# A change to a kernel

A Trainium2 kernel in raw Bass. Each change is traced through the code before it is run; then its result is given, and at the end why.

## The inputs

The reference program's inputs, by name, type and shape:

~~~text
L0_attn_x: float32 [8, 256, 256]
L0_attn_Wq: float32 [256, 256]
L0_attn_bq: float32 [256]
L0_attn_Wk: float32 [64, 256]
L0_attn_bk: float32 [64]
L0_attn_Wv: float32 [64, 256]
L0_attn_bv: float32 [64]
L0_attn_Wo: float32 [256, 256]
L0_attn_bo: float32 [256]
L0_attn_q_gain: float32 [16]
L0_ffn_router_w: float32 [8, 256]
L0_ffn_gate_w: float32 [8, 512, 256]
L0_ffn_up_w: float32 [8, 512, 256]
L0_ffn_down_w: float32 [8, 256, 512]
~~~

## The kernel

This version passes the check below. Parts that the changes do not touch are left out, as marked.

~~~python
from contextlib import ExitStack
import numpy as np
import concourse.bass as bass
from concourse import mybir
F32, F16, BF16 = (mybir.dt.float32, mybir.dt.float16, mybir.dt.bfloat16)
I32 = mybir.dt.int32
ALU, ACT, AX = (mybir.AluOpType, mybir.ActivationFunctionType, mybir.AxisListType)
P = 128
B, S, D = (8, 256, 256)
H, KVH = (16, 4)
HD = D // H
E, I = (8, 512)
# ... lines 13 to 15 left out
NT = B * S // P
BT = 4
NB = NT // BT
BLK = BT * P
KD = D // P
KI = I // P
QKVW = D + 2 * KVH * HD
QK = H + KVH
# ... lines 24 to 44 left out
NEW = [min(j for j, u in enumerate(UNITS) if u[2] == e) for e in range(E)]
BEGIN = {(a, b): min(j for j, u in enumerate(UNITS) if u[:2] == (a, b)) for a in (0, 1) for b in range(NB)}
END = {(a, b): max(j for j, u in enumerate(UNITS) if u[:2] == (a, b)) for a in (0, 1) for b in range(NB)}
PREP = [-99, 0, 12, 24, 36, 47, 58, 69, 82]
PER = 9
BATCH = 4 * PER
FIRST = 138
ITEM = [FIRST + PER * i for i in range(NI)]
def by_tile(first, second, even, odd):
    slots = [first, second]
    for t in range(2, NT, 2):
        slots += [FIRST + BATCH * (t // 2 - 2) + even, FIRST + BATCH * (t // 2 - 2) + odd]
    return slots
ATP = by_tile(108, 114, 16, 33)
ATT = [s - 4 for s in ATP]
QKVP = by_tile(110, 116, 21, BATCH + 3)
QTP = by_tile(118, 124, 30, BATCH + 12)
KTP = by_tile(118, 124, 32, BATCH + 12)
QTP2 = by_tile(125, 136, BATCH + 12, BATCH + 33)
MAXP, MAXS = ([], [])
for t_ in range(NT):
    a_ = FIRST + BATCH * (t_ // 2 - 1)
    MAXP += [(t_, j) for j in range(4 if t_ % 2 else 2)]
# ... lines 68 to 74 stand in the diff
def due(bases, s, off=0):
    return [i for i, b in enumerate(bases) if b + off == s]
def before(bases, s, off=0):
    return sum(b + off < s for b in bases) - 1
class Lane:
    def __init__(self, sem, labels, done=0):
        self.sem, self.labels = (sem, labels)
        self.per = len(labels)
        self.credit = (5 + done) * self.per
    def at(self, n, label):
        return (self.sem, self.per * (n + 5) + self.labels.index(label) + 1)
def build(nc, d):
    with ExitStack() as ctx:
        def sb(name, shape, dt):
            return ctx.enter_context(nc.sbuf_tensor(name, shape, dt))
        def sem(name):
            return ctx.enter_context(nc.semaphore(name))
        X = sb('X', [P, NT, D], F32)
        W = sb('W', [P, E, 2, 3, W3], F16)
        room = sb('room', [P, 3 * W3], F32)
        QKT = sb('QKT', [P, 2, 2, H // 2 + KVH, P], F16)
        RAW = (room[:, :].rearrange('p (j w) -> p j w', j=3), QKT[:, :, :, :, :].rearrange('p a b c q -> p (a b c q)').bitcast(F32).rearrange('p (j w) -> p j w', j=3))
        WQR = RAW[0][:, 0, 0:KD * QKVW].rearrange('p (k c) -> p k c', k=KD)
# ... lines 98 to 107 left out
        VEF, RSF = (sb('VEF', [P, BT], F32), sb('RSF', [P, BT], F32))
# ... lines 109 to 116 left out
        MXW, MAW, PEW = (sb(c, [P, 3], F32) for c in ('MXW', 'MAW', 'PEW'))
        SCW = sb('SCW', [P, 2, 3], F32)
        MX0, MT0 = (sb('MX0', [P, 3], F32), sb('MT0', [1, 3], F32))
# ... lines 120 to 124 left out
        RW = sb('RW', [P, KD, E], F32)
# ... lines 126 to 138 left out
        MH = sb('MH', [P, QK], F32)
# ... lines 140 to 161 left out
        YB = ctx.enter_context(nc.psum_tensor('YB', [P, BLK], F32))
        S0, S1, S2 = (ctx.enter_context(nc.psum_tensor(f'S{c}', [P, BLK], F32)) for c in '012')
        TAIL = (YB, S0, S1, S2)
        s_x = [sem(f's_x{i}') for i in range(5)]
        s_w = [[sem(f's_w{r}{j}') for j in range(3)] for r in range(2)]
        s_rw, s_aw, s_wq = (sem('s_rw'), sem('s_aw'), sem('s_wq'))
        s_i1, s_i2, s_ag, s_st = (sem('s_i1'), sem('s_i2'), sem('s_ag'), sem('s_st'))
        N_AW = 8
        L = {}
        later = ('p_w', 'v_mx', 'v_wr', 'v_sc')
        for name, labels in [
                ('p_w0', 'wt0 wb0 wt1 wb1 wt2 wb2'), ('v_m0', 'mx0 mx1 mx2'), ('v_s0', 'wr0 cl0 pe0 rc0 tsc sc0 wr1 cl1 pe1 rc1 gu sc1 wr2 cl2 pe2 rc2 cf sc2'),
                ('p_gu', 'g u'), ('p_y', 'y'), ('p_w', 'wt wb'), ('p_lg', 'lg'), ('p_ft', 'tp'), ('p_at', 'tp'), ('p_qt', 'q'), ('p_kt', 'k'), ('p_q2', 'q'), ('p_mx', 'ab'), ('p_qk', 'qkv'), ('p_s0', 'a0 b1 c1'), ('p_sc', 'b a c'), ('p_pv', 'pv'), ('p_op', 'tp mm'),
                ('a_t', 'tanh'), ('a_h', 'hi'), ('a_w', 'hi0 hi1 hi2 sc2'), ('a_wq', 'hi'), ('a_fx', 'xh'), ('a_fc', 'xs'), ('a_ac', 'xt'), ('a_qc', 'q'), ('a_kc', 'k'), ('a_q2', 'q'), ('a_rx', 'ex'), ('a_ax', 'xh'), ('a_e', 'b a c'), ('a_ph', 'b a c'), ('a_qh', 'qhi khi0 khi1'), ('a_ot', 'ot'),
                ('v_t', 't'), ('v_h', 'h'), ('v_y', 'y'), ('v_mx', 'mx0 mx1 mx2'), ('v_wr', 'wr dg'), ('v_sc', 'cl pe rc tsc gu cf sc'), ('v_lo', 'lo0 lo1'), ('v_wq', 'cl pe rc qs sc lo'),
                ('v_fst', 'stats'), ('v_fag', 'aggr'), ('v_fep', 'eps'), ('v_fx', 'xn'), ('v_ls', 'ls mx sub'), ('v_rp', 'sum rc p eq gt'), ('v_wt', 'cum wt'), ('v_wb', 'wtc'), ('v_wc', 'wc'),
                ('v_al', 'stats aggr eps'), ('v_ax', 'xn'), ('v_qb', 'qb'), ('v_ss', 'ss ms'), ('v_rb', 'rb1 rb0 r'), ('v_qn', 'qn'), ('v_ql', 'qlo klo'), ('v_mp', 'a b'), ('v_mm', 'm1 m2'), ('v_pv', 'rc rd ob'), ('v_op', 'ad'),
                ('g_lo', 'lo'), ('g_w', 'lo2'), ('g_frs', 'rs'), ('g_fl', 'xl'), ('g_rk', 'eq b bp'), ('g_ars', 'rs'), ('g_al', 'xl'), ('g_bo', 'bo'), ('g_sq', 'sq'), ('g_rr', 'rr sg'), ('g_qz', 'z'), ('g_ra', 'ra'), ('g_v', 'v1 r1 v2 r2 v3'), ('g_mk', 'a c'), ('g_pl', 'b a c'), ('g_rw', 'b1 r1 b2 r2 b3')]:
# ... lines 180 to 194 left out
        def logits(r):
            return (S1 if r < 3 else S2)[:, 0:BT * 3 * E]
# ... lines 197 to 200 left out
        def s0_read(eng, s):
# ... lines 202 to 204 left out
            eng.wait_ge(*L['a_fc'].at(before(FTP[:3 * BT], s), 'xs'))
            eng.wait_ge(*L['v_pv'].at(before(ITEM, s, 7), 'rd'))
        def s1_read(eng, s):
            eng.wait_ge(*L['a_e'].at(before(ITEM, s), 'b'))
            eng.wait_ge(*L['v_mp'].at(before(MAXS, s), 'b'))
            eng.wait_ge(*L['a_ac'].at(before(ATP, s), 'xt'))
# ... lines 211 to 213 left out
            if s <= PREP[E] + 7:
                e = before(PREP[:E], s, 7)
                eng.wait_ge(*(L['v_sc'].at(e, 'cl') if e else L['v_s0'].at(0, 'cl0')))
            else:
                eng.wait_ge(*L['v_wq'].at(0, 'cl'))
        def s2_read(eng, s):
# ... lines 220 to 224 left out
            eng.wait_ge(*L['a_fc'].at(before(FTP, s), 'xs'))
            eng.wait_ge(*L['v_pv'].at(before(ITEM, s, 7), 'rd'))
            eng.wait_ge(*L['v_ls'].at(before(ROUTE, s), 'ls'))
        def pe_gu(eng, k):
# ... lines 229 to 233 left out
            for jj, bank in ((0, GB[k % 2]), (1, UB[k % 2])):
                if m == 0 and NEW[e] == j:
                    eng.wait_ge(*L['a_w'].at(e, f'hi{jj}'))
                for q, (wl, xl, kk) in enumerate(((0, 0, 0), (0, 1, 0), (0, 0, 1), (0, 1, 1), (1, 0, 0), (1, 0, 1))):
                    if m == 0 and NEW[e] == j and q == 4:
                        eng.wait_ge(*L['v_lo'].at(e, f'lo{jj}'))
                    mm = eng.matmul(bank[:, :], W[:, e, wl, jj, kk * I + m * P:kk * I + (m + 1) * P], flat(XS16[:, b % 2, xl, kk, :, :], 'cq'), start=q == 0, stop=q == 5)
                mm.then_inc(L['p_gu'].sem, 1)
        def pe_y(eng, k, bank=None, ks=range(KI)):
            j, m = divmod(k, 4)
            e = UNITS[j][2]
            if bank is None:
                bank = YB
                eng.wait_ge(*L['v_y'].at(k - 1, 'y'))
            elif ks[0] == 0:
                eng.wait_ge(*L['v_y'].at(NK - 5, 'y'))
            out = bank[:, 0:D]
            if m == 0 and NEW[e] == j:
                eng.wait_ge(*L['a_w'].at(e, 'hi2'))
                eng.wait_ge(*L['g_w'].at(e, 'lo2'))
            for kk in ks:
                for hl, wl in ((0, 0), (0, 1), (1, 0)):
                    if m == 0 and wl == 0:
                        eng.wait_ge(*L['g_lo' if hl else 'a_h'].at(4 * j + kk, 'lo' if hl else 'hi'))
                    mm = eng.matmul(out, HS[:, j % 2, hl, kk, m * P:(m + 1) * P], W[:, e, wl, 2, kk * D:(kk + 1) * D], start=kk + hl + wl == 0, stop=kk == KI - 1 and hl == 1)
            if ks[-1] == KI - 1:
                mm.then_inc(L['p_y'].sem, 1)
        def pe_wt(eng, e, s):
            s1_read(eng, s)
            eng.wait_ge(*L['v_mx'].at(e, 'mx2' if e < E else 'mx0'))
            eng.transpose(S1[0:3, 0:P], MXW[:, :], ident[:, :]).then_inc(L['p_w'].sem, 1)
        def pe_wb(eng, e):
            eng.wait_ge(*L['v_wr'].at(e, 'dg'))
            eng.matmul(S1[:, P:P + 3], ones3[:, :], DGW[:, :], start=True, stop=True).then_inc(L['p_w'].sem, 1)
# ... lines 268 to 285 stand in the diff
                    mm = eng.matmul(logits(r)[:, c * 3 * E:(c + 1) * 3 * E], XS16[:, r % 2, hl, kk, c, :], flat(RWB[:, kk, :, :], 'se'), start=q == 0, stop=q == 3)
            mm.then_inc(L['p_lg'].sem, 1)
        def pe_ftp(eng, f, s):
            if f < 3 * BT:
                s0_read(eng, s)
            if f < 2 * BT or (f >= 3 * BT and f % 2 == 0):
                s2_read(eng, s)
            if f < 2 * BT:
                eng.wait_ge(*L['a_fc'].at(f - 2, 'xs'))
            if f == 0:
                eng.wait_ge(s_i2, 1)
            eng.wait_ge(*L['a_fx'].at(f, 'xh'))
            eng.wait_ge(*L['g_fl'].at(f, 'xl'))
            xf = xf_of(f)
            for q in range(2 * KD):
                mm = eng.transpose(turned(f).bitcast(F16)[:, q * P:(q + 1) * P], xf[:, q // KD, q % KD * P:(q % KD + 1) * P], ident16[:, :])
            mm.then_inc(L['p_ft'].sem, 1)
        def pe_atp(eng, t, s):
            s1_read(eng, s)
            eng.wait_ge(*L['a_ax'].at(t, 'xh'))
            eng.wait_ge(*L['g_al'].at(t, 'xl'))
            for q in range(2 * KD):
                mm = eng.transpose(S1[:, :].bitcast(F16)[:, q * P:(q + 1) * P], XA16[:, q // KD, q % KD * P:(q % KD + 1) * P], ident16[:, :])
            mm.then_inc(L['p_at'].sem, 1)
        def pe_qkv(eng, t, s):
# ... lines 311 to 313 left out
            eng.wait_ge(*L['a_ac'].at(t, 'xt'))
# ... lines 315 to 320 left out
        def pe_qtp(eng, t, s):
# ... lines 322 to 324 left out
            bank = S1 if t % 2 else S2
            for q in range(H // 2):
                mm = eng.transpose(bank[:, :].bitcast(F16)[:, q * P:(q + 1) * P], flat(QS[:, t % 2, 2 * q:2 * q + 2, :, :], 'hsc'), ident16[:, :])
# ... lines 328 to 336 left out
        def pe_max(eng, n, s):
# ... lines 338 to 346 left out
            if t % 2 == 0:
                for q in range(4):
                    kv = 2 * j + q // 2
                    for h, bank in ((0, S0), (1, S1)):
                        eng.matmul(bank[:, q * P:(q + 1) * P], QT1[rows(h), 2 * kv + q % 2, :], keys[rows(h), 0, kv, :], start=q == 0, stop=False, skip_group_check=True, tile_position=(64 * h, 0))
                for bank in (S0, S1):
                    mm = eng.matmul(bank[:, :].rearrange('p (g k) -> p g k', g=G), ident16[:, :], MB[:, :].unsqueeze(1).broadcast_to([P, G, P]), start=False, stop=True, skip_group_check=True)
            else:
                for q in range(2):
                    for h, bank in ((0, S0), (1, S1)):
                        eng.matmul(bank[:, q * 2 * P:(q + 1) * 2 * P], QT1[rows(h), 2 * j + q, :], keys[rows(h), :, j, :], start=q == 0, stop=False, skip_group_check=True, tile_position=(64 * h, 0))
                for bank in (S0, S1):
                    mm = eng.matmul(bank[:, :].rearrange('p (a b) -> p a b', a=2)[:, :, P:2 * P], ident16[:, :], MB[:, :].unsqueeze(1).broadcast_to([P, 2, P]), start=False, stop=True, skip_group_check=True)
# ... lines 360 to 366 left out
        def pe_scores(eng, i, s):
# ... lines 368 to 374 left out
            def part(bank, kt, qt, h):
                r = slice(64 * h, 64 * h + 64)
                return eng.matmul(bank[:, h * 2 * P:(h + 1) * 2 * P], qk[r, kt, H // 2 + kv, :], qk[r, qt, 2 * kv:2 * kv + 2, :], start=(bank is S0) == (h == 0), stop=False, skip_group_check=True, tile_position=(64 * h, 0))
            part(S0, 0, 0, 0).then_inc(L['p_s0'].sem, 1)
            part(S1, 0, 1, 1).then_inc(L['p_s0'].sem, 1)
            part(S2, 1, 1, 1).then_inc(L['p_s0'].sem, 1)
            eng.wait_ge(*L['p_s0'].at(i, 'b1'))
            part(S1, 0, 1, 0).then_inc(lane.sem, 1)
# ... lines 383 to 386 left out
        def pe_pv(eng, i, s):
            bank = (S0, S0, S1, S2)[i % 4]
# ... lines 389 to 393 left out
            for qt in range(2):
                for g in range(G):
                    o = bank[:, (qt * G + g) * VW:(qt * G + g + 1) * VW]
                    terms = [(0, 0)] if qt == 0 else [(1, 0), (2, 1)]
                    q = 0
                    for blk, kt in terms:
                        for ph in (PH, PL):
                            mm = eng.matmul(o, ph[:, blk, g // 2 + g % 2 * 2, :], VS[:, b % 3, kt, kv, :], start=q == 0, stop=q == 2 * len(terms) - 1)
                            q += 1
            mm.then_inc(L['p_pv'].sem, 1)
        def pe_op_tp(eng, t, s):
            s2_read(eng, s)
            eng.wait_ge(*L['v_pv'].at(4 * (t // 2) + 3, 'ob'))
            o = flat(OB[:, t // 2 % 2, t % 2, :, :], 'hc')
            for k in range(KD):
                mm = eng.transpose(S2[:, k * P:(k + 1) * P], o[:, k * P:(k + 1) * P], ident[:, :])
            mm.then_inc(L['p_op'].sem, 1)
        def pe_op_mm(eng, t):
            eng.wait_ge(*L['a_ot'].at(t, 'ot'))
            for k in range(KD):
                mm = eng.matmul(S2[:, D:2 * D], OT[:, k, :], WO[:, k, :], start=k == 0, stop=k == KD - 1)
            mm.then_inc(L['p_op'].sem, 1)
        def pe_slot(eng, s):
            if s % 2 == 0:
# ... lines 418 to 426 stand in the diff
            for e in due(PREP, s, 7):
                pe_wb(eng, e)
            for i in due(ITEM, s):
                pe_scores(eng, i, s)
            for i in due(ITEM, s, 7):
                pe_pv(eng, i, s)
            for t in due(QKVP, s):
                pe_qkv(eng, t, s)
            for t in due(QTP2, s):
                pe_qtp2(eng, t, s)
            for t in due(ATP, s):
                pe_atp(eng, t, s)
            for n in due(MAXS, s):
                pe_max(eng, n, s)
            for t in due(QTP, s):
                pe_qtp(eng, t, s)
            for t in due(KTP, s):
                pe_ktp(eng, t, s)
            for t in due(OUTP, s):
# ... lines 446 to 448 left out
            for f in due(FTP, s):
# ... lines 450 to 452 left out
        def act_tanh(eng, k):
            j, m = divmod(k, 4)
            e = UNITS[j][2]
            if m == 0 and NEW[e] == j:
                eng.wait_ge(*(L['v_sc'] if e else L['v_s0']).at(e, 'tsc'))
# ... lines 458 to 468 left out
        def act_w(eng, e, j):
            raw = RAW[e % 2]
            eng.wait_ge(*(L['v_sc'].at(e, 'sc') if e else L['v_s0'].at(0, f'sc{j}')))
# ... lines 472 to 474 left out
        def act_w2(eng, e):
            raw = RAW[e % 2]
# ... lines 477 to 480 left out
        def act_fx(eng, f):
            eng.wait_ge(*L['v_fx'].at(f, 'xn'))
            xf_freed(eng, f)
            eng.activation(xf_of(f)[:, 0, :], xn_of(f), ACT.Copy).then_inc(L['a_fx'].sem, 1)
        def act_fc(eng, f):
            r, c = divmod(f, BT)
            if r > 1:
                eng.wait_ge(*L['p_gu'].at(4 * END[(r - 2) // NB, (r - 2) % NB] + 3, 'u'))
                eng.wait_ge(*L['p_lg'].at(r - 2, 'lg'))
            eng.wait_ge(*L['p_ft'].at(f if f < 3 * BT else f | 1, 'tp'))
            eng.activation(XS16[:, r % 2, :, :, c, :].rearrange('p h k q -> p (h k) q'), turned(f).bitcast(F16).rearrange('p (a q) -> p a q', q=P), ACT.Copy).then_inc(L['a_fc'].sem, 1)
        def act_ac(eng, t):
            eng.wait_ge(*L['p_at'].at(t, 'tp'))
            eng.wait_ge(*L['p_qk'].at(t - 1, 'qkv'))
            eng.activation(flat(XTA[:, :, :, :], 'hkq'), S1[:, :].bitcast(F16)[:, 0:2 * D], ACT.Copy).then_inc(L['a_ac'].sem, 1)
        def act_qc(eng, t):
# ... lines 497 to 499 left out
            eng.activation(flat(QT1[:, :, :], 'cq'), (S1 if t % 2 else S2)[:, :].bitcast(F16), ACT.Copy).then_inc(L['a_qc'].sem, 1)
# ... lines 501 to 517 left out
        def act_ax(eng, t):
            eng.wait_ge(*L['v_ax'].at(t, 'xn'))
# ... lines 520 to 533 left out
        def act_exp(eng, i, c):
            blk, bank = {'a': (0, S0), 'b': (1, S1), 'c': (2, S2)}[c]
            if c == 'b':
                if i:
                    eng.wait_ge(*L['g_pl'].at(i - 1, 'c'))
                else:
                    eng.wait_ge(*L['v_wq'].at(0, 'lo'))
                    eng.wait_ge(*L['g_w'].at(E - 2, 'lo2'))
                    eng.wait_ge(s_ag, 7)
            eng.wait_ge(*L['p_sc'].at(i, c))
            eng.activation(flat(P32[:, blk, :, :], 'gk'), bank[:, :], ACT.Exp, scale=ESC[:, 0:1]).then_inc(L['a_e'].sem, 1)
        def act_ph(eng, i, c):
            blk = 'abc'.index(c)
            if c == 'b':
                eng.wait_ge(*L['p_pv'].at(i - 1, 'pv'))
                eng.wait_ge(*L['a_e'].at(i, 'b'))
            else:
                eng.wait_ge(*L['g_mk'].at(i, c))
            eng.activation(flat(PH[:, blk, :, :], 'gk'), flat(P32[:, blk, :, :], 'gk'), ACT.Copy).then_inc(L['a_ph'].sem, 1)
        def act_ot(eng, t):
            eng.wait_ge(*L['p_op'].at(t, 'tp'))
# ... lines 555 to 565 stand in the diff
                if e < E:
                    act_w(eng, e, 0)
                else:
                    act_wq(eng)
            for e in due(PREP, s, 10):
                if e < E:
                    act_w(eng, e, 1)
            for e in due(PREP, s, 11):
                if e < E:
                    act_w(eng, e, 2)
                    act_w2(eng, e)
            for i in due(ITEM, s, 1):
                act_exp(eng, i, 'b')
                act_exp(eng, i, 'a')
            for i in due(ITEM, s, 2):
                act_exp(eng, i, 'c')
                act_ph(eng, i, 'b')
            for i in due(ITEM, s, 3):
                act_ph(eng, i, 'a')
            for i in due(ITEM, s, 4):
                act_ph(eng, i, 'c')
            for t in due(ATT, s, 2):
                act_ax(eng, t)
            for t in due(ATP, s, 1):
                act_ac(eng, t)
            for t in due(QKVP, s, 6):
                act_qh(eng, t)
            for t in due(QTP2, s, 1):
                act_q2(eng, t)
            for t in due(QTP, s, 1):
# ... lines 596 to 603 stand in the diff
                act_fx(eng, f)
            for r in due(ROUTE, s, 1):
                act_rx(eng, r)
        def dve_t(eng, k):
            eng.wait_ge(*L['a_t'].at(k, 'tanh'))
            eng.scalar_tensor_tensor(TS[:, k % 3, :], TS[:, k % 3, :], 1.0, GB[k % 2][:, :], ALU.add, ALU.mult).then_inc(L['v_t'].sem, 1)
        def dve_h(eng, k):
            eng.wait_ge(*L['p_gu'].at(k, 'u'))
            eng.wait_ge(*L['v_t'].at(k, 't'))
            eng.scalar_tensor_tensor(TS[:, k % 3, :], TS[:, k % 3, :], H_C, UB[k % 2][:, :], ALU.mult, ALU.mult).then_inc(L['v_h'].sem, 1)
        def dve_y(eng, k, bank=None):
            j, m = divmod(k, 4)
            a, b, e = UNITS[j]
            eng.wait_ge(*L['p_y'].at(k, 'y'))
            if m == 0:
                if j < BY_EXPERT:
                    eng.wait_ge(*L['v_wc'].at(j, 'wc'))
                else:
                    eng.wait_ge(*L['v_wb'].at(NB * a + b - 2, 'wtc'))
            eng.wait_ge(*L['v_y'].at(k - 4, 'y'))
            if a and BEGIN[a, b] == j:
                eng.wait_ge(*L['v_op'].at(b * BT + m, 'ad'))
            y = (YB if bank is None else bank)[:, 0:D]
            x = X[:, b * BT + m, :]
            eng.scalar_tensor_tensor(x, y, WTC[:, b, m, e:e + 1], x, ALU.mult, ALU.add).then_inc(L['v_y'].sem, 1)
        def dve_wc(eng, j):
            _, b, e = UNITS[j]
            eng.wait_ge(*L['v_wt'].at(b, 'wt'))
            eng.wait_ge(*(L['v_sc'] if e else L['v_s0']).at(e, 'cf'))
            eng.tensor_tensor(WTC[:, b, :, e], WT[:, b, :, e], CF[:, e:e + 1].broadcast_to([P, BT]), ALU.mult).then_inc(L['v_wc'].sem, 1)
        def dve_mx(eng, e, j):
            if e < E:
                eng.wait_ge(s_w[e % 2][j], 16 * (e // 2 + 1))
                raw = RAW[e % 2][:, j, :]
# ... lines 638 to 642 left out
            eng.tensor_reduce(MXW[:, j:j + 1], raw, AX.XY if e == E else AX.X, ALU.max, apply_absolute_value=True).then_inc(L['v_mx'].sem, 1)
        def dve_wr(eng, e):
            eng.wait_ge(*L['p_w'].at(e, 'wt'))
            eng.tensor_reduce(MTW[:, :], S1[0:3, 0:P], AX.X, ALU.max).then_inc(L['v_wr'].sem, 1)
# ... lines 647 to 650 left out
        def dve_scale(eng, e):
            lane = L['v_sc']
            eng.wait_ge(*L['p_w'].at(e, 'wb'))
            eng.tensor_scalar(MAW[:, :], S1[:, P:P + 3], 1e-30, None, ALU.max).then_inc(lane.sem, 1)
            eng.wait_ge(*lane.at(e, 'cl'))
            eng.tensor_scalar(PEW[:, :].bitcast(I32), MAW[:, :].bitcast(I32), 2139095040, None, ALU.bitwise_and).then_inc(lane.sem, 1)
# ... lines 657 to 659 left out
            eng.tensor_scalar(TSC[:, e, :], PEW[:, 0:1], TANH_C, None, ALU.mult).then_inc(lane.sem, 1)
            eng.tensor_tensor(GUD[:, :], PEW[:, 0:1], PEW[:, 1:2], ALU.mult).then_inc(lane.sem, 1)
            eng.wait_ge(*lane.at(e, 'gu'))
            eng.tensor_scalar(CF[:, e:e + 1], GUD[:, :], PEW[:, 2:3], CF_C, ALU.mult, ALU.mult).then_inc(lane.sem, 1)
            eng.wait_ge(*lane.at(e, 'rc'))
            eng.tensor_scalar(SCW[:, e % 2, :], SCW[:, e % 2, :], 2.0 ** WTOP, None, ALU.mult).then_inc(lane.sem, 1)
        def dve_scale_q(eng):
            lane = L['v_wq']
            eng.wait_ge(*L['p_w'].at(E, 'wb'))
            eng.tensor_scalar(MAW[:, 0:1], S1[:, P:P + 1], 1e-30, None, ALU.max).then_inc(lane.sem, 1)
            eng.wait_ge(*lane.at(0, 'cl'))
            eng.tensor_scalar(PEW[:, 0:1].bitcast(I32), MAW[:, 0:1].bitcast(I32), 2139095040, None, ALU.bitwise_and).then_inc(lane.sem, 1)
            eng.wait_ge(*lane.at(0, 'pe'))
            eng.wait_ge(*L['a_w'].at(E - 2, 'sc2'))
            eng.reciprocal(SCW[:, 0, 0:1], PEW[:, 0:1]).then_inc(lane.sem, 1)
            eng.tensor_scalar(QSC[:, :], PEW[:, 0:1], Q_C, None, ALU.mult).then_inc(lane.sem, 1)
            eng.wait_ge(*lane.at(0, 'rc'))
            eng.tensor_scalar(SCW[:, 0, 0:1], SCW[:, 0, 0:1], 2.0 ** WTOP, None, ALU.mult).then_inc(lane.sem, 1)
        def dve_mx0(eng, j):
            eng.wait_ge(s_w[0][j], 16)
# ... lines 680 to 691 stand in the diff
            eng.reciprocal(SCW[:, 0, c], PEW[:, c]).then_inc(lane.sem, 1)
            if j == 0:
                eng.tensor_scalar(TSC[:, 0, :], PEW[:, 0:1], TANH_C, None, ALU.mult).then_inc(lane.sem, 1)
            elif j == 1:
                eng.tensor_tensor(GUD[:, :], PEW[:, 0:1], PEW[:, 1:2], ALU.mult).then_inc(lane.sem, 1)
            else:
                eng.tensor_scalar(CF[:, 0:1], GUD[:, :], PEW[:, 2:3], CF_C, ALU.mult, ALU.mult).then_inc(lane.sem, 1)
            eng.wait_ge(*lane.at(0, f'rc{j}'))
            eng.tensor_scalar(SCW[:, 0, c], SCW[:, 0, c], 2.0 ** WTOP, None, ALU.mult).then_inc(lane.sem, 1)
        def dve_lo(eng, e, j):
            eng.wait_ge(*L['a_w'].at(e, f'hi{j}'))
            eng.scalar_tensor_tensor(W[:, e, 1, j, :], RAW[e % 2][:, j, :], SCW[:, e % 2, j:j + 1], W[:, e, 0, j, :], ALU.mult, ALU.subtract).then_inc(L['v_lo'].sem, 1)
        def dve_lo_q(eng):
            eng.wait_ge(*L['a_wq'].at(0, 'hi'))
            eng.scalar_tensor_tensor(WQ16[:, 1, :, :], WQR, SCW[:, 0, 0:1], WQ16[:, 0, :, :], ALU.mult, ALU.subtract).then_inc(L['v_wq'].sem, 1)
        def dve_f_stats(eng, f):
            t, c = (f % NT, f % BT)
            if f < NT:
                eng.wait_ge(s_x[0 if f < 2 else f // BT + 1], 16)
            else:
                eng.wait_ge(*L['v_op'].at(t, 'ad'))
            eng.bn_stats(STF[:, c, :], X[:, t, :]).then_inc(L['v_fst'].sem, 1)
# ... lines 714 to 717 left out
        def dve_f_eps(eng, f):
            c = f % BT
            eng.wait_ge(*L['v_fag'].at(f, 'aggr'))
            eng.tensor_scalar(VEF[:, c:c + 1], MVF[:, c, 1:2], LN_EPS, XS ** (-2), ALU.add, ALU.mult).then_inc(L['v_fep'].sem, 1)
        def dve_f_xn(eng, f):
            c = f % BT
            eng.wait_ge(*L['g_frs'].at(f, 'rs'))
# ... lines 725 to 727 left out
            eng.tensor_scalar(xn_of(f), X[:, f % NT, :], MVF[:, c, 0:1], RSF[:, c:c + 1], ALU.subtract, ALU.mult).then_inc(L['v_fx'].sem, 1)
        def dve_r1(eng, r):
# ... lines 730 to 732 left out
            eng.tensor_reduce(LG[:, :, :], logits(r).rearrange('p (t s e) -> p t e s', t=BT, s=3), AX.X, ALU.add).then_inc(lane.sem, 1)
            eng.wait_ge(*lane.at(r, 'ls'))
            eng.tensor_reduce(LMX[:, :], LG[:, :, :], AX.X, ALU.max).then_inc(lane.sem, 1)
            eng.wait_ge(*lane.at(r, 'mx'))
            eng.tensor_tensor(LG[:, :, :], LG[:, :, :], LMX[:, :].unsqueeze(2).broadcast_to([P, BT, E]), ALU.subtract).then_inc(lane.sem, 1)
        def dve_r2(eng, r):
            lane = L['v_rp']
            eng.wait_ge(*L['a_rx'].at(r, 'ex'))
            eng.tensor_reduce(ES[:, :], EXR[:, :, :], AX.X, ALU.add).then_inc(lane.sem, 1)
# ... lines 742 to 750 left out
        def dve_r3(eng, r):
            b = r % NB
            eng.wait_ge(*L['g_rk'].at(r, 'bp'))
            eng.tensor_reduce(CUM[:, :, :], EQ[:, :, :, :], AX.X, ALU.add).then_inc(L['v_wt'].sem, 1)
# ... lines 755 to 760 left out
        def dve_a_stats(eng, t):
            lane = L['v_al']
            eng.wait_ge(*L['v_y'].at(4 * END[0, t // BT] + t % BT, 'y'))
            eng.bn_stats(STA[:, :], X[:, t, :]).then_inc(lane.sem, 1)
# ... lines 765 to 768 left out
        def dve_a_xn(eng, t):
# ... lines 770 to 772 left out
            eng.tensor_scalar(XNA[:, :], X[:, t, :], MVA[:, 0:1], RSA[:, 0:1], ALU.subtract, ALU.mult).then_inc(L['v_ax'].sem, 1)
# ... lines 774 to 780 left out
        def dve_ss(eng, t):
            eng.wait_ge(*L['g_sq'].at(t, 'sq'))
            eng.tensor_reduce(SS[:, :], SQ[:, :].rearrange('p (h c) -> p h c', c=HD), AX.X, ALU.add).then_inc(L['v_ss'].sem, 1)
# ... lines 784 to 806 left out
        def dve_max(eng, n):
# ... lines 808 to 811 left out
            for h, bank in ((0, S0), (1, S1)):
                if t % 2 == 0:
                    x, out = (bank[:, :].rearrange('p (a g k) -> p a g k', a=2, g=2), MXN[:, 2 * j:2 * j + 2, :, h])
                else:
                    x, out = (bank[:, :].rearrange('p (g k) -> p g k', g=2), MXN[:, j, :, h])
                eng.tensor_reduce(out, x, AX.X, ALU.max, negate=True).then_inc(L['v_mp'].sem, 1)
# ... lines 818 to 825 left out
        def dve_pv(eng, i):
            lane = L['v_pv']
            o = (S0, S0, S1, S2)[i % 4][:, 0:2 * G * VW].rearrange('p (g c) -> p g c', c=VW)
            eng.wait_ge(*L['p_pv'].at(i, 'pv'))
            eng.reciprocal(RC[:, :], o[:, :, VW - 1]).then_inc(lane.sem, 1)
            eng.tensor_reduce(RD[:, :, :], o[:, :, 0:3 * HD].rearrange('p g (s c) -> p g c s', s=3), AX.X, ALU.add).then_inc(lane.sem, 1)
# ... lines 832 to 834 left out
        def dve_op(eng, t):
            eng.wait_ge(*L['p_op'].at(t, 'mm'))
            eng.wait_ge(*L['g_bo'].at(t, 'bo'))
            x = X[:, t, :]
            eng.tensor_tensor(x, S2[:, D:2 * D], x, ALU.add).then_inc(L['v_op'].sem, 1)
        def dve_constants(eng):
            eng.wait_ge(s_aw, 16 * N_AW)
            lane = s_ag
            eng.tensor_reduce(GM[:, :], GN[:, :], AX.X, ALU.max, apply_absolute_value=True).then_inc(lane, 1)
# ... lines 844 to 853 left out
        def dve_slot(eng, s):
# ... lines 855 to 888 left out
            for e in due(PREP, s, 2):
                if e < E:
                    dve_mx(eng, e, 1)
            for e in due(PREP, s, 4):
                if e < E:
                    dve_mx(eng, e, 2)
            for e in due(PREP, s, 6):
                dve_wr(eng, e)
            for e in due(PREP, s, 8):
                if e < E:
                    dve_scale(eng, e)
                else:
                    dve_scale_q(eng)
            for e in due(PREP, s, 10):
                if e < E:
                    dve_lo(eng, e, 0)
                else:
                    dve_lo_q(eng)
            for e in due(PREP, s, 12):
# ... lines 908 to 915 stand in the diff
                dve_f_stats(eng, f)
                dve_f_aggr(eng, f)
                dve_f_eps(eng, f)
            for f in due(TILE, s, 1):
                dve_f_xn(eng, f)
            for r in due(ROUTE, s, 1):
                dve_r1(eng, r)
            for r in due(ROUTE, s, 2):
                dve_r2(eng, r)
            for r in due(ROUTE, s, 5):
                dve_r3(eng, r)
            if s == 60:
                dve_constants(eng)
        def pool_lo(eng, k):
            j, m = divmod(k, 4)
            eng.wait_ge(*L['a_h'].at(k, 'hi'))
            eng.tensor_tensor(HS[:, j % 2, 1, m, :], TS[:, k % 3, :], HS[:, j % 2, 0, m, :], ALU.subtract).then_inc(L['g_lo'].sem, 1)
        def pool_w(eng, e):
            eng.wait_ge(*L['a_w'].at(e, 'sc2'))
            eng.tensor_tensor(W[:, e, 1, 2, :], RAW[e % 2][:, 2, :], W[:, e, 0, 2, :], ALU.subtract).then_inc(L['g_w'].sem, 1)
        def pool_f_rs(eng, f):
            c = f % BT
            eng.wait_ge(*L['v_fep'].at(f, 'eps'))
            eng.tensor_tensor(RSF[:, c:c + 1], VEF[:, c:c + 1], MH[:, 0:1], ALU.pow).then_inc(L['g_frs'].sem, 1)
# ... lines 940 to 951 left out
        def pool_a_rs(eng, t):
            eng.wait_ge(*L['v_al'].at(t, 'eps'))
            eng.tensor_tensor(RSA[:, :], VEA[:, :], MH[:, 0:1], ALU.pow).then_inc(L['g_ars'].sem, 1)
# ... lines 955 to 957 left out
        def pool_bo(eng, t):
            eng.wait_ge(*L['v_ax'].at(t, 'xn'))
            if t == 0:
                eng.wait_ge(s_aw, 16 * N_AW)
            x = X[:, t, :]
# ... lines 963 to 972 left out
        def pool_rr(eng, t):
            eng.wait_ge(*L['v_ss'].at(t, 'ms'))
            eng.wait_ge(*L['v_qn'].at(t - 1, 'qn'))
            eng.tensor_tensor(RR[:, :], MS[:, :], MH[:, :], ALU.pow).then_inc(L['g_rr'].sem, 1)
# ... lines 977 to 1002 left out
            eng.wait_ge(*L['a_e'].at(i, c))
            eng.affine_select(out=P32[:, blk, :, :], in_=P32[:, blk, :, :], compare_op=ALU.is_ge, fill=0.0, base=0, pattern=[[0, G], [1, P]], channel_multiplier=-1).then_inc(L['g_mk'].sem, 1)
        def pool_pl(eng, i, c):
            blk = 'abc'.index(c)
            if c == 'b':
                eng.wait_ge(*L['p_pv'].at(i - 1, 'pv'))
            eng.wait_ge(*L['a_ph'].at(i, c))
            eng.tensor_tensor(flat(PL[:, blk, :, :], 'gk'), flat(P32[:, blk, :, :], 'gk'), flat(PH[:, blk, :, :], 'gk'), ALU.subtract).then_inc(L['g_pl'].sem, 1)
        def pool_constants(eng):
            eng.memset(MB[:, :], 0.0).then_inc(s_i1, 1)
            eng.wait_ge(s_i1, 8)
            eng.affine_select(out=MB[:, :], in_=MB[:, :], compare_op=ALU.is_ge, fill=MASKED, base=0, pattern=[[-1, P]], channel_multiplier=1).then_inc(s_i2, 1)
            eng.memset(VS[:, :, :, :, :], 1.0).then_inc(s_i2, 1)
            eng.memset(QS[:, :, :, :, :], 0.0).then_inc(s_i2, 1)
            eng.memset(KS[:, :, :, :, :], 0.0).then_inc(s_i2, 1)
            eng.wait_ge(s_i2, 5)
            eng.memset(KS[:, :, :, 3, 0:2], 1.0).then_inc(s_i2, 1)
        def pool_slot(eng, s):
            if s % 2 == 0 and s > 0:
# ... lines 1022 to 1028 stand in the diff
            for f in due(TILE, s, 3):
                pool_f_xl(eng, f)
            for t in due(ATT, s):
                pool_a_rs(eng, t)
            for t in due(ATT, s, 3):
                pool_a_xl(eng, t)
            for i in due(ITEM, s, 2):
                pool_mask(eng, i, 'a')
            for i in due(ITEM, s, 3):
                pool_mask(eng, i, 'c')
                pool_pl(eng, i, 'b')
            for i in due(ITEM, s, 4):
                pool_pl(eng, i, 'a')
            for i in due(ITEM, s, 5):
                pool_pl(eng, i, 'c')
            for t in due(QKVP, s, 5):
                pool_qz(eng, t)
            for t in due(QKVP, s, 2):
                pool_sq(eng, t)
                pool_ra(eng, t)
# ... lines 1049 to 1059 left out
        def sp_load(eng, j, e):
            if e > 1:
                eng.wait_ge(*L['g_w' if j == 2 else 'v_lo'].at(e - 2, f'lo{j}'))
            eng.dma_start(RAW[e % 2][:, j, :], d[('gate', 'up', 'down')[j]][e]).then_inc(s_w[e % 2][j], 16)
        def sp_store(eng, t, k):
            eng.wait_ge(*L['v_y'].at(k, 'y'))
            eng.dma_start(d['out'][t, :, :], X[:, t, :]).then_inc(s_st, 16)
        def sp_wqkv(eng):
            eng.wait_ge(*L['v_lo'].at(E - 2, 'lo0'))
            c = 0
            for w, width in (('wq', D), ('wk', KVH * HD), ('wv', KVH * HD)):
                eng.dma_start(WQR[:, :, c:c + width], d[w]).then_inc(s_wq, 16)
                c += width
        def sp_slot(eng, s):
            for e in due(PREP, s, 13):
                if 0 < e + 2 < E and e > 0:
                    for j in range(3):
                        sp_load(eng, j, e + 2)
                if e == E - 2:
                    sp_wqkv(eng)
            for b in range(NB - 1):
                if s == 8 * (END[1, b] + 2) + 4:
                    for m in range(BT):
                        sp_store(eng, b * BT + m, 4 * END[1, b] + m)
        block = ctx.enter_context(nc.Block())
# ... lines 1085 to 1096 stand in the diff
                eng.dma_start(X[:, b * BT:(b + 1) * BT, :], xt[:, b * BT:(b + 1) * BT, :]).then_inc(s_x[i], 16)
            c = 0
            for w, width in (('q', D), ('k', KVH * HD), ('v', KVH * HD)):
                eng.dma_start(BQKV[:, c:c + width], bc(d['b' + w])).then_inc(s_aw, 16)
                c += width
            eng.dma_start(WO[:, :, :], d['wo']).then_inc(s_aw, 16)
            eng.dma_start(BO[:, :], bc(d['bo'])).then_inc(s_aw, 16)
            eng.dma_start(GN[:, :], bc(d['gain'])).then_inc(s_aw, 16)
            eng.dma_start(COS[:, :, :], d['cos']).then_inc(s_aw, 16)
            eng.dma_start(SIN[:, :, :], d['sin']).then_inc(s_aw, 16)
            for s in range(SLOTS + 1):
                sp_slot(eng, s)
            for m in range(BT):
                sp_store(eng, NT - BT + m, NK - BT + m)
            eng.wait_ge(s_st, 16 * NT)
        @block.gpsimd
        def _(eng):
            give_credit(eng, 'g_')
            eng.memset(ident[:, :], 0.0).then_inc(s_i1, 1)
            eng.memset(MH[:, :], -0.5).then_inc(s_i1, 1)
            eng.memset(ones3[:, :], 1.0).then_inc(s_i1, 1)
            eng.memset(ident16[:, :], 0.0).then_inc(s_i1, 1)
            eng.wait_ge(s_i1, 4)
            eng.affine_select(out=ident[:, :], in_=ident[:, :], compare_op=ALU.not_equal, fill=1.0, base=0, pattern=[[-1, P]], channel_multiplier=1).then_inc(s_i1, 1)
            eng.affine_select(out=ident16[:, :], in_=ident16[:, :], compare_op=ALU.not_equal, fill=1.0, base=0, pattern=[[-1, P]], channel_multiplier=1).then_inc(s_i2, 1)
            eng.wait_ge(*L['v_fep'].at(BT - 1, 'eps'))
            eng.tensor_tensor(RSF[:, :], VEF[:, :], MH[:, 0:BT], ALU.pow).then_inc(L['g_frs'].sem, BT)
            for f in range(BT):
                pool_f_xl(eng, f)
            eng.wait_ge(*L['v_fep'].at(2 * BT - 1, 'eps'))
            eng.wait_ge(*L['v_fx'].at(BT - 1, 'xn'))
            eng.tensor_tensor(RSF[:, :], VEF[:, :], MH[:, 0:BT], ALU.pow).then_inc(L['g_frs'].sem, BT)
            lane = L['g_rw']
            eng.wait_ge(s_rw, 16)
            eng.tensor_copy(RWB[:, :, 0, :], RW[:, :, :]).then_inc(lane.sem, 1)
            eng.wait_ge(*lane.at(0, 'b1'))
            eng.tensor_tensor(RWR[:, 0, :, :], RW[:, :, :], RWB[:, :, 0, :], ALU.subtract).then_inc(lane.sem, 1)
            eng.wait_ge(*lane.at(0, 'r1'))
            eng.tensor_copy(RWB[:, :, 1, :], RWR[:, 0, :, :]).then_inc(lane.sem, 1)
            eng.wait_ge(*lane.at(0, 'b2'))
            eng.tensor_tensor(RWR[:, 1, :, :], RWR[:, 0, :, :], RWB[:, :, 1, :], ALU.subtract).then_inc(lane.sem, 1)
            eng.wait_ge(*lane.at(0, 'r2'))
            eng.tensor_copy(RWB[:, :, 2, :], RWR[:, 1, :, :]).then_inc(lane.sem, 1)
            eng.memset(LOW[:, :, :], 1.0).then_inc(s_i1, 1)
            eng.wait_ge(s_i1, 6)
            eng.affine_select(out=LOW[:, :, :], in_=LOW[:, :, :], compare_op=ALU.is_ge, fill=0.0, base=-1, pattern=[[1, E], [-1, E]], channel_multiplier=0).then_inc(s_i1, 1)
            eng.wait_ge(s_i1, 7)
            for s in range(SLOTS + 1):
                pool_slot(eng, s)
# ... lines 1146 to 1157 stand in the diff
                act_fc(eng, 2 * j)
                act_fc(eng, 2 * j + 1)
                act_w(eng, 0, j)
            for s in range(SLOTS + 1):
                act_slot(eng, s)
        @block.vector
        def _(eng):
            give_credit(eng, 'v_')
            for f in range(BT):
                dve_f_stats(eng, f)
            for f in range(BT):
                dve_f_aggr(eng, f)
            eng.wait_ge(*L['v_fag'].at(BT - 1, 'aggr'))
            eng.tensor_scalar(VEF[:, :], MVF[:, :, 1], LN_EPS, XS ** (-2), ALU.add, ALU.mult).then_inc(L['v_fep'].sem, BT)
            dve_mx0(eng, 0)
            for f in range(2):
                dve_f_xn(eng, f)
            dve_wr0(eng, 0)
            for f in range(2, BT):
                dve_f_xn(eng, f)
            dve_scale0(eng, 0)
            dve_mx0(eng, 1)
            for f in range(BT, BT + 2):
                dve_f_stats(eng, f)
# ... lines 1182 to 1187 stand in the diff
                dve_f_aggr(eng, f)
# ... lines 1189 to 1196 stand in the diff
                dve_y(eng, NK - BT + m, TAIL[m])
        @block.tensor
        def _(eng):
# ... lines 1200 to 1208 stand in the diff
            pe_wb0(eng, 1)
            for s in range(SLOTS):
                pe_slot(eng, s)
            for ks in (range(KI - 1), range(KI - 1, KI)):
                for m in range(BT):
                    pe_y(eng, NK - BT + m, TAIL[m], ks)
def kernel(**inputs):
    import concourse.bacc as bacc
    from concourse.bass_utils import run_bass_kernel_spmd as run
    def ktile(w):
        return np.ascontiguousarray(w.T.reshape(-1, P, w.shape[0]).transpose(1, 0, 2))
    def experts(w):
        return np.ascontiguousarray(np.stack([ktile(w[e]).reshape(P, -1) for e in range(E)]))
    f = {k: np.asarray(v) for k, v in inputs.items()}
    a, m = "L0_attn_", "L0_ffn_"
    t = np.arange(S, dtype=np.float32)
    inv = (1.0 / 10000.0 ** (np.arange(0, HD, 2, dtype=np.float32) / HD)).astype(np.float32)
    freqs = np.outer(t, inv).astype(np.float32)
    rope = lambda z: np.ascontiguousarray(z.astype(np.float32).reshape(2, P, HD // 2).transpose(1, 0, 2))
    arrays = {
        "x": f[a + "x"].reshape(B * S, D),
        "gate": experts(f[m + "gate_w"]), "up": experts(f[m + "up_w"]), "down": experts(f[m + "down_w"]),
        "rw": ktile(f[m + "router_w"]),
# ... lines 1232 to 1242 left out
~~~

## The check

Each version is built for the chip and then run in the instruction-level simulator with its race detector on. The run must end, and the outputs must be finite and agree with the reference within bounds. A version can fail by a data race, a semaphore race, a deadlock, NaN or inf, wrong values, a read of memory that it has not written, or a refusal by the build. The simulator fills memory that was never written with NaN and refuses most reads of bytes that still belong to an earlier tile.

## Change 1, to the kernel above

~~~diff
--- before.py
+++ after.py
@@ -68,7 +68,7 @@
     MAXS += [[120, 122], [126, 128, 130, 132]][t_] if t_ < 2 else [[a_ + 3, a_ + 5], [a_ + 14, a_ + 21, a_ + 23, a_ + 30]][t_ % 2]
 MAXN = [MAXP.index((t, 3 if t % 2 else 1)) for t in range(NT)]
 OUTP = [FIRST + BATCH * (t // 2 + 1) + (5, 14)[t % 2] for t in range(NT - 2)] + [ITEM[-1] + 9, ITEM[-1] + 13]
-FTP = [-99] * BT + [3 + c for c in range(BT)] + [98 + 3 * c for c in range(BT)] + [FIRST + 14, FIRST + 14, FIRST + 23, FIRST + 23]
+FTP = [-99] * BT + [4 + c for c in range(BT)] + [98 + 3 * c for c in range(BT)] + [FIRST + 14, FIRST + 14, FIRST + 23, FIRST + 23]
 FTP += [FIRST + BATCH * (t // 2 + 1) + 23 for t in range(NT - 2)] + [OUTP[-1] + 8, OUTP[-1] + 8]
 TILE = [s - 4 - (f % 2 == 0 and f >= 3 * BT) for f, s in enumerate(FTP)]
 ROUTE = [3, 11, 112, FIRST + 25] + [FIRST + BATCH * (2 * b + 2) + 25 for b in range(NB - 1)] + [FTP[-1] + 2]
@@ -268,18 +268,17 @@
         def pe_wt0(eng, j):
             eng.wait_ge(*L['v_m0'].at(0, f'mx{j}'))
             if j == 2:
-                eng.wait_ge(*L['v_s0'].at(0, 'cl0'))
-            bank = (S1, YB, S1)[j]
+                eng.wait_ge(*L['v_s0'].at(0, 'cl1'))
+            bank = (S1, YB, YB)[j]
             eng.transpose(bank[0:1, 0:P], MX0[:, j:j + 1], ident[:, :]).then_inc(L['p_w0'].sem, 1)
         def pe_wb0(eng, j):
             eng.wait_ge(*L['v_s0'].at(0, f'wr{j}'))
-            bank = (S1, YB, S1)[j]
+            bank = (S1, YB, YB)[j]
             eng.matmul(bank[:, P:P + 1], ones3[0:1, :], MT0[:, j:j + 1], start=True, stop=True).then_inc(L['p_w0'].sem, 1)
         def pe_lg(eng, r, s):
             (s1_read if r < 3 else s2_read)(eng, s)
             if r == 0:
                 eng.wait_ge(*L['g_rw'].at(0, 'b3'))
-                eng.wait_ge(*L['v_s0'].at(0, 'cl2'))
             eng.wait_ge(*L['a_fc'].at(BT * r + BT - 1, 'xs'))
             for c in range(BT):
                 for q, (hl, kk) in enumerate(((0, 0), (0, 1), (1, 0), (1, 1))):
@@ -418,9 +417,9 @@
                 pe_gu(eng, s // 2)
             elif s > 8:
                 pe_y(eng, (s - 9) // 2)
-            if s == 0:
+            if s == 2:
                 pe_wt0(eng, 2)
-            if s == 2:
+            if s == 4:
                 pe_wb0(eng, 2)
             for e in due(PREP, s, 5):
                 pe_wt(eng, e, s)
@@ -555,11 +554,13 @@
             eng.wait_ge(*L['p_op'].at(t - 1, 'mm'))
             eng.activation(flat(OT[:, :, :], 'kq'), S2[:, 0:D], ACT.Copy).then_inc(L['a_ot'].sem, 1)
         def act_slot(eng, s):
+            for f in due(FTP[:2 * BT], s, 1):
+                act_fc(eng, f)
             if s % 2 == 1:
                 act_tanh(eng, (s - 1) // 2)
             elif s > 0:
                 act_hi(eng, (s - 2) // 2)
-            if s == 4:
+            if s == 6:
                 act_w(eng, 0, 2)
                 act_w2(eng, 0)
             for e in due(PREP, s, 9):
@@ -596,8 +597,8 @@
                 act_qc(eng, t)
             for t in due(KTP, s, 1):
                 act_kc(eng, t)
-            for f in due(FTP, s, 1):
-                act_fc(eng, f)
+            for f in due(FTP[2 * BT:], s, 1):
+                act_fc(eng, f + 2 * BT)
             for t in due(OUTP, s, 1):
                 act_ot(eng, t)
             for f in due(TILE, s, 2):
@@ -680,12 +681,12 @@
             eng.tensor_reduce(MX0[:, j:j + 1], RAW[0][:, j, :], AX.X, ALU.max, apply_absolute_value=True).then_inc(L['v_m0'].sem, 1)
         def dve_wr0(eng, j):
             eng.wait_ge(*L['p_w0'].at(0, f'wt{j}'))
-            eng.tensor_reduce(MT0[:, j:j + 1], (S1, YB, S1)[j][0:1, 0:P], AX.X, ALU.max).then_inc(L['v_s0'].sem, 1)
+            eng.tensor_reduce(MT0[:, j:j + 1], (S1, YB, YB)[j][0:1, 0:P], AX.X, ALU.max).then_inc(L['v_s0'].sem, 1)
         def dve_scale0(eng, j):
             lane = L['v_s0']
             c = slice(j, j + 1)
             eng.wait_ge(*L['p_w0'].at(0, f'wb{j}'))
-            eng.tensor_scalar(MAW[:, c], (S1, YB, S1)[j][:, P:P + 1], 1e-30, None, ALU.max).then_inc(lane.sem, 1)
+            eng.tensor_scalar(MAW[:, c], (S1, YB, YB)[j][:, P:P + 1], 1e-30, None, ALU.max).then_inc(lane.sem, 1)
             eng.wait_ge(*lane.at(0, f'cl{j}'))
             eng.tensor_scalar(PEW[:, c].bitcast(I32), MAW[:, c].bitcast(I32), 2139095040, None, ALU.bitwise_and).then_inc(lane.sem, 1)
             eng.wait_ge(*lane.at(0, f'pe{j}'))
@@ -908,8 +909,10 @@
                 if e < E:
                     dve_lo(eng, e, 1)
             if s == 1:
+                dve_mx0(eng, 2)
+            if s == 3:
                 dve_wr0(eng, 2)
-            if s == 3:
+            if s == 5:
                 dve_scale0(eng, 2)
             for f in due(TILE[2 * BT:], s):
                 f += 2 * BT
@@ -1022,7 +1025,7 @@
                 pool_lo(eng, (s - 2) // 2)
             for f in due(TILE[2 * BT:], s):
                 pool_f_rs(eng, f + 2 * BT)
-            if s == 4:
+            if s == 6:
                 pool_w(eng, 0)
             if s == 40:
                 pool_constants(eng)
@@ -1085,12 +1088,20 @@
         @block.sync
         def _(eng):
             xt = d['x'].rearrange('(n p) d -> p n d', p=P)
-            for i, (a, b) in enumerate(((0, 2), (2, 4), (4, 8))):
-                if i == 2:
-                    eng.dma_start(RAW[0][:, 1, :], d['up'][0]).then_inc(s_w[0][1], 16)
+            def x_load(i, a, b):
                 eng.dma_start(X[:, a:b, :], xt[:, a:b, :]).then_inc(s_x[i], 16)
-            for j in range(3):
-                sp_load(eng, j, 2)
+            x_load(0, 0, 2)
+            x_load(1, 2, 4)
+            sp_load(eng, 0, 0)
+            sp_load(eng, 1, 0)
+            x_load(2, 4, 8)
+            sp_load(eng, 2, 0)
+            eng.dma_start(RW[:, :, :], d['rw']).then_inc(s_rw, 16)
+            for e in (1, 2):
+                for j in range(3):
+                    sp_load(eng, j, e)
+            for i in (3, 4):
+                x_load(i, (i - 1) * BT, i * BT)
             bc = lambda v: v.rearrange('(a n) -> a n', a=1).broadcast_to([P, v.shape[0]])
             for i in (3, 4):
                 b = i - 1
@@ -1146,12 +1157,6 @@
         @block.scalar
         def _(eng):
             give_credit(eng, 'a_')
-            for e in range(2):
-                for j in range(3):
-                    if e or j != 1:
-                        eng.dma_start(RAW[e][:, j, :], d[('gate', 'up', 'down')[j]][e]).then_inc(s_w[e][j], 16)
-                if e == 0:
-                    eng.dma_start(RW[:, :, :], d['rw']).then_inc(s_rw, 16)
             for f in range(BT):
                 act_fx(eng, f)
             for j in range(2):
@@ -1182,6 +1187,7 @@
             dve_wr0(eng, 1)
             dve_scale0(eng, 1)
             dve_lo(eng, 0, 0)
+            dve_lo(eng, 0, 1)
             for f in range(BT + 2, 2 * BT):
                 dve_f_stats(eng, f)
             for f in range(BT, 2 * BT):
@@ -1189,8 +1195,6 @@
             eng.wait_ge(*L['v_fag'].at(2 * BT - 1, 'aggr'))
             eng.wait_ge(*L['g_frs'].at(BT - 1, 'rs'))
             eng.tensor_scalar(VEF[:, :], MVF[:, :, 1], LN_EPS, XS ** (-2), ALU.add, ALU.mult).then_inc(L['v_fep'].sem, BT)
-            dve_lo(eng, 0, 1)
-            dve_mx0(eng, 2)
             for s in range(SLOTS + 1):
                 dve_slot(eng, s)
             for m in range(BT):
@@ -1200,9 +1204,9 @@
             give_credit(eng, 'p_')
             eng.wait_ge(s_i1, 5)
             pe_wt0(eng, 0)
+            pe_wb0(eng, 0)
             for f in range(2):
                 pe_ftp(eng, f, FTP[0])
-            pe_wb0(eng, 0)
             for f in range(2, BT):
                 pe_ftp(eng, f, FTP[0])
             pe_wt0(eng, 1)
~~~

### Trace

1. Hunks in order.
- `FTP`: the second group moves from 3..6 to 4..7, which also shifts `TILE` for f=4..7.
- `pe_wt0`/`pe_wb0`: j=2 moves from bank S1 to YB and waits for `cl1` instead of `cl0`. `pe_lg` loses its wait for `cl2`.
- `pe_slot`: the two j=2 steps move to slots 2 and 4.
- `act_slot`: `act_fc` for f<8 goes first in the slot; `act_w(0,2)` and `act_w2(0)` move to slot 6; later `act_fc` calls use the offset list.
- `dve_wr0`/`dve_scale0`: j=2 reads YB.
- `dve_slot`: `mx0(2)`, `wr0(2)` and `scale0(2)` are at slots 1, 3 and 5.
- `pool_slot`: `pool_w(0)` moves to slot 6.
- Sync block: it now has the loads of X, RAW and RW, sems s_x, s_w and s_rw. The scalar block loses its DMAs.
- Vector preamble: `dve_lo(0,1)` is earlier and `mx0(2)` is gone from it. Tensor preamble: `wb0(0)` comes before the first `pe_ftp`.

2. FTP shift. For f=4..7, `TILE` is 0..3. `dve_f_xn` runs at slots 1..4, `act_fx` at 2..5, `pool_f_xl` at 3..6, `pe_ftp` at 4..7 and `act_fc` at 5..8. The stats for these f are in the preamble, and `TILE[2 * BT:]` excludes them from the slots. Does slot 8 on the tensor queue, `pe_gu(4)`, deadlock if it needs f=7? `act_fc(7)` is first in ACT slot 8 and needs only `p_ft` of 7, issued in PE slot 7. No cycle.

3. `due(FTP[2 * BT:], s, 1)` yields indices from 0 and the call adds `2 * BT`, so f=8 onward is right. `due(FTP[:2 * BT], s, 1)` gives f=4..7; the -99 entries never match.

4. Counter order. `p_w0` labels run wt0 wb0 wt1 wb1 wt2 wb2. The tensor queue now issues wt0, wb0, ftp 0..3, wt1, wb1, then wt2 in slot 2 and wb2 in slot 4: same order. `v_s0` goes wr0, scale0(0), wr1, scale0(1), wr2, scale0(2). `v_m0` goes mx0, mx1, mx2. `v_lo` goes lo0, lo1. All match.

5. Start-up deadlock? `pe_wb0(0)` waits for `wr0`. DVE reaches `dve_wr0(0)` after `mx0(0)` and `f_xn` 0 and 1. These need Pool's `g_frs`, which waits for `v_fep` given earlier on DVE. None of them needs `pe_ftp`. `dve_lo(0,1)` waits for `hi1`. ACT reaches that after `act_fc(2)` and `act_fc(3)`, whose transposes precede `pe_wt0(1)`, and after sc1 from `dve_scale0(1)`, which precedes the wait. It closes.

6. The j=2 chain: DVE slot 1 mx2, PE slot 2 wt2, DVE slot 3 wr2, PE slot 4 wb2, DVE slot 5 cl2..sc2, ACT slot 6 `act_w(0,2)`, then Pool slot 6 `pool_w(0)`. Each wait looks back to an earlier slot. `mx0(2)` waits for `s_w[0][2]` at 16, now from `sp_load(eng, 2, 0)`.

7. Bank YB. wt2 overwrites YB after `cl1`, the last reader of wb1, has finished. wb2 waits for `wr2`, the reader of wt2. The next writer is `pe_y(0)` at slot 9. Does it wait for cl2's read? The credit-like `v_y` of -1 does not say so. But `eng.wait_ge(*L['a_w'].at(e, 'hi2'))` with e's first unit does: hi2 follows sc2, which follows cl2. Engines are kept apart on YB.

8. Bank S1 without the `cl2` wait. `pe_lg(0)` at slot 3 calls `s1_read`, where `before(PREP[:E], 3, 7)` is 0: only -99+7 lies below 3. The wait is for `cl0`. The only start-up users of S1 are now wt0/wb0, last read by cl0. The removed wait is no longer needed, and `pe_wt(1)` at slot 5 gets the same guard.

9. Sync block, weights. `sp_load(eng, j, 0)` and `sp_load(eng, j, 1)` skip the wait since `e > 1` is false; they increment `s_w[0][j]` and `s_w[1][j]` once each. Then e=2 waits for lo0, lo1 and lo2 of expert 0 (lo2 in Pool slot 6), none of which needs a later SP command. The gate, up and down loads and RW exist once each, since the scalar loop is removed.

10. Sync block, X. The new loop runs `x_load(i, (i - 1) * BT, i * BT)` for i=3 and 4: tiles 8..11 on `s_x[3]`, tiles 12..15 on `s_x[4]`. Is the old load of those tiles removed? The hunk ends with unchanged context `for i in (3, 4):` / `b = i - 1`, and the next printed line remains: `eng.dma_start(X[:, b * BT:(b + 1) * BT, :], xt[:, b * BT:(b + 1) * BT, :]).then_inc(s_x[i], 16)`. For i=3, b=2 this is X[:, 8:12] again; for i=4, b=3 it is X[:, 12:16] again. So each half is written twice, and each semaphore ends at 32.

11. Is anything between the two writes? SP runs the i=3 and i=4 loads, defines `bc`, and issues both again, with no `wait_ge` between. "DMA: Bandwidth & Descriptors" in the Trainium skill states that DMAs on one queue are not ordered in their writes; only the completion semaphore orders them. So two writes to X[:, 8:12, :] are unordered, and likewise for 12..15. This holds on every schedule.

12. Readers. `dve_f_stats(8)` at slot 94 waits for `s_x[3]` at 16, and nothing printed waits for 32. The same page warns that with two DMAs in flight on one semaphore, their per-engine increments can mix to reach 16 before either has landed in full. The wait stands at slot 94, while the overlapping writes are issued near the start. Both copies carry the same bytes, so the values may well be right; the overlap remains.

13. Remaining: the `s_aw` loads still number 8 with `N_AW = 8` (three biases, wo, bo, gain, cos, sin) and follow as before. `s_x[0..2]` each get one load: tiles 0-1, 2-3 and 4-7, matching the indices in `dve_f_stats`.

14. Weighing: the YB move and the slot shifts close on their waits. The duplicate loads of X tiles 8..15 do not: two unordered writes of the same SBUF bytes, met early and on every schedule. The `s_x[3]` wait ranks second. The forecast is a data race on X.

Verdict before the run: it fails with a data race (chance of passing: 4 in 100).

### Result

The version failed with a data race.

~~~text
RaceCondition: Single-core race (core 0)
WRITE(X) without proper synchronization with prior op WRITE(X) that updates s_x3 to 16, but this WRITE only waited on s_x3 >= 0. Both are SDMA packets (numbered per (queue, engine) ring, over the whole run, in the order their producers registered them): prior is packets on HWDGE queue of SP (qSPDynamicHW) engines 0,1,2,3,4,5,6,7,8,9,10,11,12,13,14,15 (#13 on engine 0); current is packets on HWDGE queue of SP (qSPDynamicHW) engines 0,1,2,3,4,5,6,7,8,9,10,11,12,13,14,15 (#15 on engine 0): same ring (engine 0), but no packet from #13 up to (not including) #15 carries DMB or WB, and a bit on the l [cut]
Prior Instruction I-68 :  SP DMACopy out=[dt.float32@X_set+2048:[[4096, 128], [256, 4], [1, 256]]] in=[dt.float32@in_x_set+262144:[[256, 128], [32768, 4], [1, 256]]] queue=qSPDynamicHW mode=Copy oob_is_err=True cce_op=AluOpType.bypass single_packet=False ant_dge_precooked=True  update:S[s_x3]+=16
Current Instruction I-70 :  SP DMACopy out=[dt.float32@X_set+2048:[[4096, 128], [256, 4], [1, 256]]] in=[dt.float32@in_x_set+262144:[[256, 128], [32768, 4], [1, 256]]] queue=qSPDynamicHW mode=Copy oob_is_err=True cce_op=AluOpType.bypass single_packet=False ant_dge_precooked=True  update:S[s_x3]+=16
~~~

## Trying a fix

Steps 10 and 11 found it: I-68, which takes `s_x3` to 16, is the new `x_load`; I-70 is the old loop's load, both at `X_set+2048` (tile 8). The ring text is cut. One load per half must remain; deleting the old loop keeps the regrouped loads and also mends `s_x[4]`.

~~~diff
--- before.py
+++ after.py
@@ -1104,7 +1104,4 @@
                 x_load(i, (i - 1) * BT, i * BT)
             bc = lambda v: v.rearrange('(a n) -> a n', a=1).broadcast_to([P, v.shape[0]])
-            for i in (3, 4):
-                b = i - 1
-                eng.dma_start(X[:, b * BT:(b + 1) * BT, :], xt[:, b * BT:(b + 1) * BT, :]).then_inc(s_x[i], 16)
             c = 0
             for w, width in (('q', D), ('k', KVH * HD), ('v', KVH * HD)):
~~~

Tiles 8..11 and 12..15 are then written once each, and `s_x[3]` and `s_x[4]` end at 16, the count that `dve_f_stats` waits for. Nothing else used `b`, and `N_AW` stays 8. The remaining risk is a hidden fault in the YB move or in the shifted start-up slots, where `xf_freed` and `turned` are left out. The printed waits there close, so a pass is likely. Chance of passing: 86 in 100.

The patched version passed the check.

The run confirms that the duplicate loads of X were the only fault the check could find, in the simulator; the patched version was not run on a chip. Deleting the old loop cures the fault: each half is loaded once, and `s_x[3]` and `s_x[4]` each end at 16. It adds no order and gives up no part of the change. The printed sync block shows no other duplicate load to mend.

## Why change 1 failed

The deciding rule is on the DMA page of the Trainium skill: writes of two DMAs on one engine or queue are not ordered, and only a wait for the full completion semaphore orders them. Before the change the first loop stopped at i=2, so the later loop was the sole load of these tiles.

On a chip the two copies write identical bytes, so their mutual order alone changes nothing. The first printed wait on s_x3 comes only at slot 94, so actual harm is unclear; not run.

The trace in hindsight. The forecast was right. Step 10 decided it by reading the unchanged context loop against the new one, and step 11 supplied the ordering rule. One sentence of step 6 is too broad: "Each wait looks back to an earlier slot" does not hold for `pool_w(0)`, which in Pool slot 6 waits for `sc2` from `act_w2(0)` in ACT slot 6. That is harmless, since the step lists the ACT work first and none of the printed waits of that work is for `pool_w(0)`. The rest of `act_w` and `act_w2` is left out, so that this work gives `sc2` and does not wait for `pool_w(0)` is inferred from the labels and from the patched version's pass.

The message confirms the pair on `s_x[3]`; the pair on `s_x[4]` follows from the same loop but is not named.

The second increment of `s_x[3]` is gone from the patched version with the duplicate loop. That version's pass also supports the closures on YB, S1 and start-up order in the simulator. Steps 2 and 7 leaned on `UNITS`, whose definition is left out; step 8 leaned on `turned`, also left out.

To carry over. When a change gathers or moves DMA loads, check that the old issue of each load is gone, including in unchanged context lines; a duplicate with no wait between the two gives unordered writes, and on the same semaphore it counts past what the old waits expect.
